# A change to a kernel

A Trainium2 kernel in raw Bass. Each change is traced through the code before it is run; then its result is given, and at the end why.

## The inputs

From the reference program:

~~~python
kernel_name = 'mk_metaformer_d2_conv_nhwc768_r4_4c4161'
~~~

The reference program's inputs, by name, type and shape:

~~~text
x: float32 [8, 16, 16, 192]
L0_conv_qkv_w: float32 [576, 192]
L0_conv_qkv_b: float32 [576]
L0_conv_proj_w: float32 [192, 192]
L0_conv_proj_b: float32 [192]
L0_conv_rel_pos_h: float32 [27, 16]
L0_conv_rel_pos_w: float32 [27, 16]
L0_ffn_in_weight: float32 [768, 192]
L0_ffn_in_bias: float32 [768]
L0_ffn_out_weight: float32 [768, 192]
L1_conv_w1: complex64 [4, 48, 48]
L1_conv_b1: complex64 [4, 48]
L1_conv_w2: complex64 [4, 48, 48]
L1_conv_b2: complex64 [4, 48]
L1_conv_Wb: float32 [192, 192]
L1_conv_bb: float32 [192]
L1_ffn_gate_w: float32 [8, 192]
L1_ffn_w1: float32 [8, 192, 768]
L1_ffn_b1: float32 [8, 768]
L1_ffn_w2: float32 [8, 768, 192]
L1_ffn_b2: float32 [8, 192]
~~~

## The kernel

This version passes the check below. Parts that the changes do not touch are left out, as marked.

~~~python
from contextlib import ExitStack
import concourse.bass as bass
from concourse import mybir
F32 = mybir.dt.float32
BF16 = mybir.dt.bfloat16
I32 = mybir.dt.int32
ALU = mybir.AluOpType
ACT = mybir.ActivationFunctionType
X = mybir.AxisListType.X
ds = bass.ds
P = 128
NIMG = 8
SIDE = 16
TOK = SIDE * SIDE
NTOK = NIMG * TOK
NT = NTOK // P
D = 192
C = 96
WS = 14
WIN = WS * WS
NH = 12
HD = 16
NPAIR = NH // 2
MAINC = WS * SIDE
EDGE = TOK - WIN
PAD0 = P
PAD1 = WIN - PAD0
KBLK = TOK + PAD1
KCOLS = PAD0 + NIMG * KBLK
HALF = 64
KROWS = HALF + 48
AUG = 48
HID = 768
HT = HID // P
FREQ = SIDE * (SIDE // 2 + 1)
FT = FREQ // 2
NE = 8
NTILE = 39
CAP = NTOK + P
FREE = NE * CAP
# ... lines 41 to 46 stand in the diff
MAX_AHEAD = 10
MAX_AT = [range(a, b) for a, b in ((10, 12), (12, 14), (14, 16), (16, 18), (18, 20), (20, 20),
                                   (0, 2), (2, 5), (5, 8), (8, 10))]
MAX_BANKS = (0, 1, 7)
SCORE_BANKS = (2, 3, 4)
# ... lines 52 to 57 stand in the diff
        def sb(name, shape, dt=F32, stack=ctx):
            return stack.enter_context(nc.sbuf_tensor(name, shape, dt))
        def sem(name):
            return ctx.enter_context(nc.semaphore(name))
        def dram(name, shape, dt=F32):
            return nc.dram_tensor(name, shape, dt, kind="Internal").ap()
        ps = ctx.enter_context(nc.psum_tensor("ps", [P, 8, 512], F32))
        q_d = [dram(f"q_d{k}", (D, NTOK), dt) for k, dt in enumerate((F32, BF16))]
        k_d = [dram(f"k_d{k}", (D, KCOLS), dt) for k, dt in enumerate((F32, BF16))]
        rel_d = [[dram(f"rel{r}_d{k}", (NH * WS, NTOK), dt) for r in "hw"] for k, dt in enumerate((F32, BF16))]
# ... lines 68 to 70 left out
        ident = sb("ident", [P, P])
# ... lines 72 to 76 left out
        v_all = sb("v_all", [P, 2 * NIMG + NIMG + 1, D], stack=att)
        vp = sb("vp", [P, 2, 2 * NIMG + NIMG + 1, 2, 32], stack=att)
        qa = sb("qa", [KROWS, 2, NTOK], stack=att)
        qb = sb("qb", [KROWS, 2, NTOK], BF16, stack=att)
        ka = sb("ka", [KROWS, 2, KCOLS], stack=att)
        kb = sb("kb", [KROWS, 2, KCOLS], BF16, stack=att)
# ... lines 83 to 85 left out
        erow = sb("erow", [8, 2, P], stack=att)
        pre = ExitStack()
        qt = sb("qt", [C, 2, NTOK], stack=pre)
# ... lines 89 to 106 stand in the diff
        ot = sb("ot", [P, 2, 512], stack=att)
        ott = sb("ott", [P, 512], stack=att)
        onr = sb("onr", [P, 512], stack=att)
# ... lines 110 to 181 left out
        over_ht = memory(DOWN + 4 * 4 * D, xh_at - 2 * 4 * 4 * DX)
        xs = over_ht("xs", [P, XB, DX])
        wst = over_ht("wst", [P, 2, W1W])
# ... lines 185 to 194 stand in the diff
                 "a_x a_xf a_p1 a_y1 a_p2 a_y2 a_out moe_in xz "
                 "n_stat n_aggr n_var n_sd n_inv g_n g_t g_xt g_ps gchain g_exp g_both g_col g_rank g_run g_slot g_tab sc "
# ... lines 197 to 217 stand in the diff
                    copy(out_[:, :, 4 * WS * j:4 * WS * (j + 1)].rearrange("p b (r w) -> p r b w", r=4),
                         rows[:, :, 0:n].rearrange("p r (b w) -> p r b w", b=NIMG), "relh_ok")
                    copy(out_[:, :, MAINC + 8 * j:MAINC + 8 * (j + 1)].rearrange("p b (r w) -> p r b w", r=4),
                         rows[:, :, n:P].rearrange("p r (b w) -> p r b w", b=NIMG), "relh_ok")
                else:
                    cols = bank.rearrange("p (r b h) -> p r b h", r=4, b=NIMG)
                    full = out_[:, :, 0:MAINC].rearrange("p b (h w) -> p w b h", w=WS)
                    if j < 3:
                        copy(full[:, 4 * j:4 * j + 4], cols, "relw_ok")
# ... lines 227 to 234 stand in the diff
            return slice(e * HALF, e * HALF + AUG)
        @block.sync
        def _(sp):
            for name in from_one:
                sp.sem_inc(s[name], 1)
            def tokens(j):
                sp.dma_start(x[:, 4 * j:4 * j + 4, :], a["xp"].rearrange("t p d -> p t d")[:, 4 * j:4 * j + 4, :]
# ... lines 242 to 284 stand in the diff
                    r = e * HALF
                    sq = s[("lb" if low else "lf") + str(n)]
                    if queries_keys:
                        sp.dma_start(Q[r:r + HD, n, :], q_d[low][ds(HD * e + 2 * HD * p, HD), :]).then_inc(sq, 16)
                        sp.dma_start(K[r:r + HD, n, :], k_d[low][ds(HD * e + 2 * HD * p, HD), :]).then_inc(sq, 16)
                    if positions:
                        for kind in range(2):
                            sp.dma_start(Q[r + HD + WS * kind:r + HD + WS * (kind + 1), n, :],
                                         rel_d[low][kind][ds(WS * e + 2 * WS * p, WS), :]).then_inc(sq, 16)
            def max_rows(p, n):
                sp.wait_ge(s["m_row_ok"], 2 * p + 2)
                for e in range(2):
                    r = e * HALF + AUG - 1
                    row = qa[r:r + 1, n, :].rearrange("o (b t) -> o b t", b=NIMG)[:, :, 0:WIN]
                    sp.dma_start(row, mrow[8 * e:8 * e + 8, n, :]).then_inc(s["m_in"], 16)
                    row = qa[r:r + 1, n, :].rearrange("o (bp par t) -> o bp par t", bp=NIMG // 2, par=2)
# ... lines 301 to 328 stand in the diff
            def store_outputs(p, to_dram):
                sp.wait_ge(s["o_ok"], 1 + 2 * p + 2)
                for par in range(2):
                    for e in range(2):
                        r = HALF * par + 32 * e
                        src = ot[r:r + HD, :, :].rearrange("p k t -> p (k t)").rearrange("p (bp t) -> p bp t", bp=4)
                        if to_dram:
                            dst = o_d[HD * e + 2 * HD * p:HD * e + 2 * HD * p + HD, :]
                        else:
                            first = HD * e + 2 * HD * p - C
                            dst = ao[first:first + HD, 1, :]
                        dst = dst.rearrange("p (bp t) -> p bp t", bp=4)
                        sp.dma_start(dst[:, :, TOK * par:TOK * par + TOK], src).then_inc(s["o_out"], 16)
# ... lines 342 to 354 left out
            for k in range(2):
                sp.wait_ge(s["o_ok"], 1 + 2 * (NPAIR - 1) + k + 1)
                for par in range(2):
                    for e in range(2):
                        r = HALF * par + 32 * e
                        rows = slice(C - 2 * HD + HD * e, C - HD + HD * e)
                        dst = ao[rows, 1, 4 * TOK * k:4 * TOK * (k + 1)].rearrange("p (q par t) -> p q par t", q=2, par=2)
# ... lines 362 to 377 left out
            for e in range(NE):
                first = sp.value_load(next_i[0:1, e:e + 1], min_val=0, max_val=FREE - P)
# ... lines 380 to 382 left out
            def load_rows(j, b, first=None):
                if first is None:
                    first = first_slot_of(j)
                sp.dma_start(xs[:, b, :], xs_d[ds(first, P), :]).then_inc(s[f"xs_in{b}"], 16)
            sp.wait_ge(s["g_tab"], 2)
            firsts = [first_slot_of(j) for j in range(XB)]
# ... lines 389 to 401 left out
        def _(pool):
            done = [0]
            def alone(ins):
# ... lines 405 to 422 stand in the diff
                        vp[0:rows, nbuf, lo:hi, :, 0:HD],
                        v_all[0:rows, lo:hi, ds(p * 32, 32)].rearrange("p k (e d) -> p k e d", e=2)
                    ).then_inc(s["v_pair"], 1)
                    pool.wait_ge(s["v_pair"], p * 2 + (1 if lo == 0 else 2))
# ... lines 427 to 439 stand in the diff
            late_op(nc.gpsimd.memset(xt[C:C + 1, :, :], 1.0))
            for dst, name in ((wproj, "wproj"), (wb, "wb")):
                nc.gpsimd.dma_start(dst[0:C], a[name][0:C]).then_inc(s["w2_in"], 16)
                nc.gpsimd.dma_start(dst[C:C + 1], a[name][C:C + 1]).then_inc(s["w2_in"], 16)
            for dst, name in ((win, "win"), (wout, "wout"), (dft, "dft"), (idft, "idft"), (ab1, "ab1")):
                nc.gpsimd.dma_start(dst[:], a[name]).then_inc(s["w2_in"], 16)
            nc.gpsimd.dma_start(aw1[:, :, 0:2, :], a["aw1"]).then_inc(s["w2_in"], 16)
            nc.gpsimd.dma_start(aw2[:, :, 0, :, :], a["aw2"]).then_inc(s["w2_in"], 16)
            nc.gpsimd.dma_start(aw2[:, :, 1, 1, :], a["aw2"][:, :, 0, :]).then_inc(s["w2_in"], 16)
            nc.gpsimd.dma_start(ab2[:], a["ab2"].broadcast_to([FT, 4 * C])).then_inc(s["w2_in"], 16)
            pool.wait_ge(s["w2_in"], 16 * 13)
            late_op(nc.gpsimd.tensor_scalar(aw1[:, :, 2, :], aw1[:, :, 1, :], -1.0, None, ALU.mult))
            late_op(nc.gpsimd.tensor_scalar(aw2[:, :, 1, 0, :], aw2[:, :, 0, 1, :], -1.0, None, ALU.mult))
            with pool.Fori(0, NPAIR // 2 - 1) as it:
                for nbuf in range(2):
                    pool.wait_ge(s["pv"], 1 + 10 * it + 5 * nbuf + 5)
# ... lines 456 to 470 left out
            for j in range(NTILE):
# ... lines 472 to 474 left out
                if j >= 3:
                    first = pool.value_load(add_wait[0:1, j:j + 1], min_val=16, max_val=16 * NTILE)
# ... lines 477 to 481 left out
                nc.gpsimd.indirect_dma_start(
                    acc, bass.IndirectOffsetOnAxis(ap=place_i[:, j % 2:j % 2 + 1], axis=0), ys[:, j % 2, :], None,
                    compute_op=ALU.add).then_inc(s[f"added{u}"], 16)
# ... lines 485 to 487 left out
        def _(act):
            def copy(dst, src, done):
                nc.scalar.activation(dst, src, ACT.Copy).then_inc(s[done], 1)
# ... lines 491 to 494 left out
            act.wait_ge(s["spare_ok"], 1)
            prepare(ACT.Sqrt)
            parts = [0]
            def deviation(lo, hi):
# ... lines 499 to 528 stand in the diff
                        turn_max(p + 1, 1 - n)
                    act.wait_ge(s["t_ps"], 20 * p + tu + 1)
                    if tu < 4:
                        dst, src = pte[:, tu % 2, tu // 2, :], ps[:, SCORE_BANKS[tu % 3], 0:NIMG * EDGE]
                    else:
                        dst, src = pt[:, (tu - 4) % 8, :], ps[0:98, SCORE_BANKS[tu % 3], 0:2 * WIN]
                    nc.scalar.activation(dst, src, ACT.Exp).then_inc(s["t_exp"], 1)
            def turn_max(p, n):
                act.wait_ge(s["m_turned"], p + 1)
                nc.scalar.activation(mrow[:, n, :], ps[0:16, MAX_BANKS[2], 0:WIN], ACT.Copy).then_inc(s["m_row_ok"], 1)
# ... lines 539 to 546 stand in the diff
            exps(NPAIR - 2, 0, True)
            exps(NPAIR - 1, 1, False)
            def turned_tokens(group):
                act.wait_ge(s["t4"], 1 + group + 1)
                for c in range(2):
                    copy(xt[0:C, c, :], ps[0:C, c, :], "xt4_ok")
            def turned_hidden(group):
                act.wait_ge(s["t4"], 1 + group + 1)
                for c in range(2):
                    copy(xh[:, c, :], ps[:, c, :], "xt4_ok")
            def gelus(it):
                for m in range(HT):
                    act.wait_ge(s["h_ps"], it * (HT // 2) + m // 2 + 1)
                    if m == 0:
                        act.wait_ge(s["f_ps"], 1 + it * 2)
                    nc.scalar.activation(ht[:, m, :], ps[:, 2 + m % 4, :], ACT.Gelu,
                                         bias=win[:, W1W - HT + m:W1W - HT + m + 1]).then_inc(s["h_ok"], 1)
# ... lines 564 to 567 left out
            def rectified(it):
                for k in range(4):
                    act.wait_ge(s["a_p1"], it * 4 + k + 1)
                    nc.scalar.activation(y1[:, k // 2, k % 2, :, :].rearrange("p i f -> p (i f)"),
                                         ps[0:C, 2 + k, 0:2 * FREQ], ACT.Relu,
                                         bias=ab1[:, k // 2, k % 2:k % 2 + 1]).then_inc(s["a_y1"], 1)
# ... lines 574 to 637 left out
        def _(dve):
# ... lines 639 to 645 left out
            def variances(n, lo, hi, eps):
# ... lines 647 to 651 left out
                nc.vector.tensor_scalar(rstd[:, lo:hi], mv[:, lo:hi, 1], eps, None, ALU.add).then_inc(s["var_ok"], 1)
# ... lines 653 to 657 left out
            nc.vector.memset(spare[:], 1.0).then_inc(s["spare_ok"], 1)
# ... lines 659 to 664 left out
            inv_std(0, 4)
            def normal_image(u, t):
# ... lines 667 to 718 stand in the diff
                    e, b = mu % 2, mu // 2
                    dst = negm[0:98, n, 8 * e + b:8 * e + b + 17:16]
                    src = ps[0:98, MAX_BANKS[mu % 3], 0:2 * WIN].rearrange("p (q k) -> p q k", q=2)
                else:
                    e, hb = mu % 2, (mu - 16) // 2
                    dst = nege[:, n, 4 * e + 2 * hb:4 * e + 2 * hb + 2]
                    src = ps[:, MAX_BANKS[mu % 3], :].rearrange("p (q k) -> p q k", q=2)
                nc.vector.tensor_reduce(dst, src, X, ALU.max, negate=True).then_inc(s["m_red"], 1)
            def by_block(t):
                return t.rearrange("p (b c) -> p b c", c=32)
            def sums_out(p, k, step):
                done = 2 * p + k
                if step == 0:
                    dve.wait_ge(s["pv"], 1 + 5 * p + (3, 5)[k])
# ... lines 733 to 741 left out
                else:
                    dve.wait_ge(s["o_nrm"], done + 1)
                    if k == 0:
                        dve.wait_ge(s["o_out"], 1 + 64 * p)
                    nc.vector.transpose(ot[:, k, :], onr[:]).then_inc(s["o_ok"], 1)
            def pair(p, n):
                first = p == 0
# ... lines 749 to 754 left out
                for mu in range(MAX_AHEAD):
                    if p + 2 < NPAIR:
                        maxima(p + 2, n, mu)
# ... lines 758 to 770 stand in the diff
                sums_out(NPAIR - 1, 1, step)
            def carry_wait():
                nc.vector.tensor_copy(carry4[:], ident[0:1, 0:1])
            def onto_residual(t, bank, made, group_tile=None):
                xi = x[:, ds(t, 2), :]
                nc.vector.tensor_tensor(xi, xi, ps[:, bank, 0:2 * D].rearrange("p (k d) -> p k d", k=2), ALU.add
                                        ).then_inc(s["res"], 1)
                dve.wait_ge(s["res"], 1 + made + 1)
                if group_tile is not None:
                    carry_wait()
                for k in range(2):
                    if group_tile is None:
                        stats(t + k)
                    else:
                        nc.vector.bn_stats(st4[:, group_tile + k, :], x[:, ds(t + k, 1), :]).then_inc(s["n_stat"], 1)
# ... lines 786 to 985 left out
        def _(pe):
            mm = nc.tensor.matmul
            def two(dst, lhs, rhs):
# ... lines 989 to 1050 stand in the diff
                        dst = ps[0:84, bank, q * P:(q + 1) * P]
                        if kind == 0:
                            mm(dst[:, 0:NIMG * WS], table, qi[:, :, WS * i:WS * i + WS], start=True, stop=True)
                            last = mm(dst[:, NIMG * WS:P], table, qi[:, :, MAINC + 2 * i:MAINC + 2 * i + 2],
                                      start=True, stop=True)
                        elif i < WS:
                            last = mm(dst, table, qi[:, :, i:MAINC:WS], start=True, stop=True)
# ... lines 1058 to 1064 stand in the diff
                if mu == 2:
                    pe.wait_ge(s["m_row_ok"], 2 * p)
                if mu >= 3:
                    pe.wait_ge(s["m_red"], 20 * p + mu - 2)
                else:
                    pe.wait_ge(s["m_red"], 20 * p)
                if mu < 16:
                    e, b = mu % 2, mu // 2
                    for q in range(2):
                        last = mm(ps[0:98, bank, q * WIN:(q + 1) * WIN],
                                  qb[head(e), n, b * TOK + 98 * q:b * TOK + 98 * q + 98],
                                  kb[head(e), n, key_cols(b):key_cols(b) + WIN], start=True, stop=True)
                else:
                    e, hb = mu % 2, (mu - 16) // 2
                    for k in range(4):
                        b = 4 * hb + k
                        par, q = b % 2, k // 2
                        r = slice(HALF * par, HALF * par + HALF)
                        lhs = qb[head(e), n, b * TOK + TOK - HALF:b * TOK + TOK]
                        mm(ps[r, bank, q * 256:q * 256 + P], lhs, kb[head(e), n, 0:P], start=True, stop=True)
                        last = mm(ps[r, bank, q * 256 + P:q * 256 + 256], lhs,
                                  kb[head(e), n, key_cols(b) + WIN:key_cols(b) + KBLK], start=True, stop=True)
                last.then_inc(s["m_ps"], 1)
# ... lines 1088 to 1148 left out
            def pair(p, n):
                first = p == 0
                for j in range(10):
# ... lines 1152 to 1166 left out
                    for mu in mus[2:]:
                        max_unit(whose, buf, mu)
                    if j in PRODUCT_AT:
# ... lines 1170 to 1186 stand in the diff
                pair(p, p % 2)
            product(NPAIR - 1, 1, 4)
            def project(i, bank):
# ... lines 1190 to 1193 left out
            def turn(src):
# ... lines 1195 to 1197 left out
                last.then_inc(s["t4"], 1)
            pe.wait_ge(s["w2_in"], 16 * 13)
            pe.wait_ge(s["ones_ok"], 4)
            pe.wait_ge(s["ao_in"], 32)
            pe.wait_ge(s["o_out"], 1 + 64 * (NPAIR - 1))
# ... lines 1203 to 1397 left out
def constants():
# ... lines 1399 to 1402 left out
    kconst = np.zeros((32, KCOLS), np.float32)
    def put(col, kh, kw, pens):
        kconst[kh, col] = 1
# ... lines 1406 to 1408 left out
        kconst[31, col] = 1
# ... lines 1410 to 1421 left out
    qconst = np.zeros((4, NIMG, TOK), np.float32)
    for i in range(3):
        qconst[i][:, win == i + 1] = BIG
    qconst = qconst.reshape(4, NTOK)
# ... lines 1426 to 1434 left out
    scan0[:, :, 0] = 0
    free_rows = np.zeros((P, DX), np.float32)
    free_rows[:, D] = NTOK + np.arange(P)
# ... lines 1438 to 1443 stand in the diff
        "rev": np.broadcast_to(np.arange(NE, 0, -1, dtype=np.float32), (P, 4, NE)),
        "step128": np.broadcast_to(P * j, (P, NE, 40)),
# ... lines 1446 to 1455 left out
def chunked(w, bias=None):
    import numpy as np
    n = w.shape[1]
    out = np.zeros((C + (bias is not None), 2, n), np.float32)
    out[:C] = w.reshape(2, C, n).transpose(1, 0, 2)
    if bias is not None:
        out[C, 1] = bias
    return out
def packed(w, b):
    import numpy as np
    cols = w.reshape(D, HT, P)
# ... lines 1467 to 1472 stand in the diff
    out = np.zeros((n * r, n * c), blocks.dtype)
    for i in range(n):
        out[i * r:(i + 1) * r, i * c:(i + 1) * c] = blocks[i]
    return out
def layout(v):
    import numpy as np
# ... lines 1479 to 1485 stand in the diff
        arr[name] = np.stack([diagonal(np.stack([tab[i + WS - 1 - np.arange(WS)].T] * 6)) for i in range(WS)], 1)
    arr["win"] = packed(v["L0_ffn_in_weight"].T, v["L0_ffn_in_bias"])
# ... lines 1488 to 1517 left out
~~~

## The check

Each version is built for the chip and then run in the instruction-level simulator with its race detector on. The run must end, and the outputs must be finite and agree with the reference within bounds. A version can fail by a data race, a semaphore race, a deadlock, NaN or inf, wrong values, a read of memory that it has not written, or a refusal by the build. The simulator fills memory that was never written with NaN and refuses most reads of bytes that still belong to an earlier tile.

## Change 1, to the kernel above

~~~diff
--- before.py
+++ after.py
@@ -41,6 +41,7 @@
 GROUPS = NT // 4
 DX = D + 4
 XB = 4
+WQKV = 6 * D
 W1W = HT * P + HT // 2 * P + HT
 BIG = -1.0e30
 DOWN, UP = 122144, 181376
@@ -52,6 +53,8 @@
 LINKS = 31
 INVERT_AT = 2
 TURN_AT = 6
+REL_BANKS = (0, 4, 2, 2)
+FIRST_MAX_AT = {(2, 2): 2, (2, 3): 4, (3, 0): 7, (3, 1): 10, (3, 2): 13, (3, 3): 16}
 PRODUCT_AT = {3: 0, 4: 1, 6: 2, 8: 3}
 def metaformer(nc, a, out):
     with ExitStack() as ctx:
@@ -89,18 +92,20 @@
         relh = sb("relh", [C, WS, 84], stack=pre)
         relw = sb("relw", [C, WS, 84], stack=pre)
         lowq = sb("lowq", [C, 2, NTOK], BF16, stack=pre)
-        rels = sb("rels", [84, 2, NTOK], stack=pre)
+        rels = sb("rels", [84, 4, NTOK], stack=pre)
+        lowr = sb("lowr", [84, 4, NTOK], BF16, stack=pre)
         proj = ExitStack()
         xn1 = sb("xn1", [P, 2, 2, D], stack=proj)
-        xt1 = sb("xt1", [C + 1, 2, 2, KBLK], stack=proj)
-        pad_x = sb("pad_x", [C + 1, 2, PAD0], stack=proj)
-        wqkv = sb("wqkv", [C + 1, 2, 3 * D], stack=proj)
+        xt1 = sb("xt1", [P, 2, 2, KBLK], stack=proj)
+        wqkv = sb("wqkv", [P, WQKV], stack=proj)
+        bqk = sb("bqk", [C, 4], stack=proj)
+        bks = sb("bks", [C, 2], stack=proj)
+        bv = sb("bv", [P, D], stack=proj)
         kst = sb("kst", [C, 2, 2, KBLK], stack=proj)
         kpad = sb("kpad", [C, 2, PAD0], stack=proj)
         lowk = sb("lowk", [C, 2, 2, KBLK], BF16, stack=proj)
         lowp = sb("lowp", [C, 2, PAD0], BF16, stack=proj)
         proj.close()
-        lowr = sb("lowr", [84, 2, NTOK], BF16, stack=pre)
         pre.close()
         pt = sb("pt", [98, 8, 2 * WIN], stack=att)
         pte = sb("pte", [P, 2, 2, NIMG * EDGE], stack=att)
@@ -185,10 +190,10 @@
         hts = over_ht("hts", [P, 2, HT, P])
         ys = over_ht("ys", [P, 2, D])
         yb = over_ht("yb", [P, D])
-        names = ("spare_ok x_in0 x_in1 x_in2 x_in3 ident_in rel_in w1_in w2_in w3_in "
+        names = ("spare_ok x_in0 x_in1 x_in2 x_in3 ident_in b_in rel_in w1_in w2_in w3_in "
                  "stat_ok aggr_ok var_ok sd_ok rstd_ok ones_ok zero_ok "
                  "n1 t1 xt1_ok q1_ps k1_ps v1_ps q1_ok k1_ok v1_ok k1_out0 k1_out1 q1_out kp_out "
-                 "rel_ps relh_ok relw_ok rel_out0 rel_out1 low_ok k1_low q1_low c_low0 c_low1 "
+                 "rel_ps relh_ok relw_ok rel_out0 rel_out1 low_ok0 low_ok1 low_ok2 low_ok3 k1_low q1_low bks_ok pad_ok "
                  "const_in lb0 lb1 lf0 lf1 v_pair "
                  "m_ps m_red m_turned m_row_ok m_in t_ps t_exp pv o_zero o_tr o_rec o_nrm o_ok o_out o_last0 o_last1 "
                  "ao_in p_ps res n4 t4 xt4_ok h_ps h_ok f_ps "
@@ -197,21 +202,22 @@
                  "tchain free_in res_out "
                  "xs_in0 xs_in1 xs_in2 xs_in3 e_t e_xt e_wc e_h e_g e_y e_yb e_place e_wd e_w e_ys added0 added1")
         s = {n: sem(n) for n in names.split()}
-        from_one = ("xt1_ok q1_ok k1_ok k1_low v1_ok t1 k1_out0 k1_out1 o_ok t_exp pv o_out res t4 f_ps "
+        from_one = ("xt1_ok q1_ok k1_ok v1_ok t1 o_ok t_exp pv o_out res t4 f_ps "
                     "a_x a_y2 a_out e_ys").split()
         block = ctx.enter_context(nc.Block())
         def rel_done(eng, r):
             eng.wait_ge(s[("relh_ok", "relw_ok")[r % 2]], (8, 5)[r % 2] * (r // 2 + 1))
         def keys_stored(eng):
             for k in range(2):
-                eng.wait_ge(s[f"k1_out{k}"], 1 + 16 * 4 * (NIMG // 2))
-            eng.wait_ge(s["kp_out"], 64)
+                eng.wait_ge(s[f"k1_out{k}"], 32 * (NIMG // 2))
+            eng.wait_ge(s["kp_out"], 32)
+            eng.wait_ge(s["q1_out"], 32 * NIMG)
         def rel_copies(eng, copy, r):
             kind = r % 2
-            out_ = rels[:, kind, :].rearrange("p (b t) -> p b t", b=NIMG)
+            out_ = rels[:, r, :].rearrange("p (b t) -> p b t", b=NIMG)
             for j in range(4):
                 eng.wait_ge(s["rel_ps"], 4 * r + j + 1)
-                bank = ps[0:84, 4 * kind + j, :]
+                bank = ps[0:84, REL_BANKS[r] + j, :]
                 if kind == 0:
                     rows = bank.rearrange("p (r x) -> p r x", r=4)
                     n = NIMG * WS
@@ -227,8 +233,6 @@
                     else:
                         copy(full[:, 12:14], cols[:, 0:2], "relw_ok")
                         copy(out_[:, :, MAINC:].rearrange("p b (h w) -> p w b h", w=2), cols[:, 2:4], "relw_ok")
-        def low_rows(n):
-            return (qb[:, n, :], qa[:, n, :]), (kb[:, n, :], ka[:, n, :])
         def key_cols(b):
             return PAD0 + b * KBLK
         def head(e):
@@ -242,43 +246,45 @@
                              ).then_inc(s[f"x_in{j}"], 16)
             tokens(0)
             sp.dma_start(ident[:], a["ident"]).then_inc(s["ident_in"], 16)
-            sp.dma_start(wqkv[0:C], a["wqkv"][0:C]).then_inc(s["w1_in"], 16)
-            sp.dma_start(wqkv[C:C + 1], a["wqkv"][C:C + 1]).then_inc(s["w1_in"], 16)
+            sp.dma_start(wqkv[:], a["wqkv"]).then_inc(s["w1_in"], 16)
+            sp.dma_start(bqk[:], a["bqk"]).then_inc(s["b_in"], 16)
+            sp.dma_start(bv[:], a["bv"].broadcast_to([P, D])).then_inc(s["b_in"], 16)
             for j in range(1, 4):
                 tokens(j)
             sp.dma_start(relh[:], a["relh"]).then_inc(s["rel_in"], 16)
             sp.dma_start(relw[:], a["relw"]).then_inc(s["rel_in"], 16)
-            sp.wait_ge(s["zero_ok"], 8)
-            for n in range(2):
-                for e in range(2):
+            def key_rows(low):
+                return (k_d[low].rearrange("(g c) t -> c g t", g=2), (kst, lowk)[low], (kpad, lowp)[low])
+            sp.wait_ge(s["pad_ok"], 6)
+            for low in range(2):
+                k_out, _, pad = key_rows(low)
+                sp.dma_start(k_out[:, :, 0:PAD0], pad[:]).then_inc(s["kp_out"], 16)
+            for i in range(NIMG):
+                u = i % 2
+                sp.wait_ge(s["k1_low"], i + 1)
+                for low in range(2):
+                    k_out, src, _ = key_rows(low)
+                    sp.dma_start(k_out[:, :, PAD0 + i * KBLK:PAD0 + (i + 1) * KBLK], src[:, u]
+                                 ).then_inc(s[f"k1_out{u}"], 16)
+                sp.wait_ge(s["q1_low"], i + 1)
+                for low, src in enumerate((qt, lowq)):
+                    sp.dma_start(q_d[low].rearrange("(g c) t -> c g t", g=2)[:, :, i * TOK:(i + 1) * TOK],
+                                 src[:, :, i * TOK:(i + 1) * TOK]).then_inc(s["q1_out"], 16)
+                if i < 4:
+                    n, e = i // 2, i % 2
                     sp.dma_start(qa[e * HALF + 44:e * HALF + 48, n, :], a["qconst"]).then_inc(s["const_in"], 16)
                     sp.dma_start(ka[e * HALF + 16:e * HALF + 48, n, :], a["kconst"]).then_inc(s["const_in"], 16)
+                    sp.dma_start(qb[e * HALF + 44:e * HALF + 48, n, :], a["qconst_low"].bitcast(BF16)
+                                 ).then_inc(s["const_in"], 16)
+                    sp.dma_start(kb[e * HALF + 16:e * HALF + 48, n, :], a["kconst_low"].bitcast(BF16)
+                                 ).then_inc(s["const_in"], 16)
             sp.dma_start(xs_d[FREE:, :], a["free_rows"]).then_inc(s["free_in"], 16)
-            with sp.Fori(0, NIMG // 2) as it:
-                for u in range(2):
-                    sp.wait_ge(s["k1_low"], 1 + 2 * it + u + 1)
-                    for gq in range(2):
-                        sp.dma_start(k_d[0][gq * C:(gq + 1) * C, ds(PAD0 + KBLK * u + it * (2 * KBLK), KBLK)],
-                                     kst[:, u, gq, :]).then_inc(s[f"k1_out{u}"], 16)
-                        sp.dma_start(k_d[1][gq * C:(gq + 1) * C, ds(PAD0 + KBLK * u + it * (2 * KBLK), KBLK)],
-                                     lowk[:, u, gq, :]).then_inc(s[f"k1_out{u}"], 16)
-            sp.wait_ge(s["q1_ok"], 1 + NIMG)
-            for gq in range(2):
-                sp.dma_start(q_d[0][gq * C:(gq + 1) * C, :], qt[:, gq, :]).then_inc(s["q1_out"], 16)
-            sp.wait_ge(s["q1_low"], 1)
-            for gq in range(2):
-                sp.dma_start(q_d[1][gq * C:(gq + 1) * C, :], lowq[:, gq, :]).then_inc(s["q1_out"], 16)
-            sp.wait_ge(s["k1_ok"], 1 + NIMG + 1)
-            sp.wait_ge(s["k1_low"], 1 + NIMG + 1)
-            for gq in range(2):
-                sp.dma_start(k_d[0][gq * C:(gq + 1) * C, 0:PAD0], kpad[:, gq, :]).then_inc(s["kp_out"], 16)
-                sp.dma_start(k_d[1][gq * C:(gq + 1) * C, 0:PAD0], lowp[:, gq, :]).then_inc(s["kp_out"], 16)
             def store_rels(r):
                 gq, kind = r // 2, r % 2
                 rel_done(sp, r)
-                sp.dma_start(rel_d[0][kind][gq * 84:(gq + 1) * 84, :], rels[:, kind, :]).then_inc(s[f"rel_out{kind}"], 16)
-                sp.wait_ge(s["low_ok"], r + 1)
-                sp.dma_start(rel_d[1][kind][gq * 84:(gq + 1) * 84, :], lowr[:, kind, :]).then_inc(s[f"rel_out{kind}"], 16)
+                sp.dma_start(rel_d[0][kind][gq * 84:(gq + 1) * 84, :], rels[:, r, :]).then_inc(s[f"rel_out{kind}"], 16)
+                sp.wait_ge(s[f"low_ok{r}"], 1)
+                sp.dma_start(rel_d[1][kind][gq * 84:(gq + 1) * 84, :], lowr[:, r, :]).then_inc(s[f"rel_out{kind}"], 16)
             def load_pair(p, n, low, queries_keys=True, positions=True):
                 Q, K = (qb, kb) if low else (qa, ka)
                 for e in range(2):
@@ -301,28 +307,29 @@
                     sp.dma_start(row[:, :, :, WIN:],
                                  erow[4 * e:4 * e + 4, n, :].rearrange("p (par t) -> p par t", par=2)[:, :, 4:]
                                  ).then_inc(s["m_in"], 16)
-            store_rels(0)
             keys_stored(sp)
-            sp.wait_ge(s["q1_out"], 64)
-            sp.wait_ge(s["c_low0"], 2)
-            sp.wait_ge(s["c_low1"], 2)
             load_pair(0, 0, 1, positions=False)
             load_pair(0, 0, 0, positions=False)
-            sp.wait_ge(s["low_ok"], 2)
-            for e in range(2):
-                for kind in range(2):
+            for kind in range(2):
+                rel_done(sp, kind)
+                sp.wait_ge(s[f"low_ok{kind}"], 1)
+                for e in range(2):
                     first = e * HALF + HD + WS * kind
                     sp.dma_start(qb[first:first + WS, 0, :], lowr[WS * e:WS * e + WS, kind, :]
                                  ).then_inc(s["lb0"], 16)
+                for e in range(2):
+                    first = e * HALF + HD + WS * kind
+                    sp.dma_start(qa[first:first + WS, 0, :], rels[WS * e:WS * e + WS, kind, :]
+                                 ).then_inc(s["lf0"], 16)
+            store_rels(0)
             store_rels(1)
             for k in range(2):
                 sp.wait_ge(s[f"rel_out{k}"], 32)
-            load_pair(0, 0, 0, queries_keys=False)
             load_pair(1, 1, 1)
+            max_rows(0, 0)
+            load_pair(1, 1, 0)
             store_rels(2)
-            max_rows(0, 0)
             store_rels(3)
-            load_pair(1, 1, 0)
             for k in range(2):
                 sp.wait_ge(s[f"rel_out{k}"], 64)
             load_pair(2, 0, 1)
@@ -405,18 +412,8 @@
                 ins.then_inc(s["zero_ok"], 1)
                 done[0] += 1
                 pool.wait_ge(s["zero_ok"], done[0])
-            alone(nc.gpsimd.memset(xt1[:], 0.0))
-            alone(nc.gpsimd.memset(pad_x[:], 0.0))
-            alone(nc.gpsimd.memset(xt1[C:C + 1, :, :, :], 1.0))
-            alone(nc.gpsimd.memset(pad_x[C:C + 1, :, :], 1.0))
+            alone(nc.gpsimd.memset(xt1[:, :, :, TOK:], 0.0))
             alone(nc.gpsimd.memset(vp[:, :, :, :, HD:], 1.0))
-            for n in range(2):
-                alone(nc.gpsimd.memset(ka[:, n, :], 0.0))
-            alone(nc.gpsimd.memset(qa[:], 0.0))
-            pool.wait_ge(s["const_in"], 16 * 8)
-            for k, (dst, src) in enumerate(low_rows(0)):
-                nc.gpsimd.tensor_copy(dst, src).then_inc(s["c_low0"], 1)
-                pool.wait_ge(s["c_low0"], k + 1)
             def values(p, nbuf):
                 for lo, hi, rows in ((0, 2 * NIMG, 98), (2 * NIMG, 3 * NIMG + 1, P)):
                     nc.gpsimd.tensor_copy(
@@ -427,13 +424,15 @@
             pool.wait_ge(s["v1_ok"], 1 + 2 * NIMG + 1)
             values(0, 0)
             values(1, 1)
+            for r in (2, 3):
+                rel_done(pool, r)
+                nc.gpsimd.tensor_copy(lowr[:, r, :], rels[:, r, :]).then_inc(s[f"low_ok{r}"], 1)
             lates = [0]
             def late_op(ins):
                 ins.then_inc(s["ones_ok"], 1)
                 lates[0] += 1
                 pool.wait_ge(s["ones_ok"], lates[0])
             keys_stored(pool)
-            pool.wait_ge(s["q1_out"], 64)
             for k in range(2):
                 pool.wait_ge(s[f"rel_out{k}"], 64)
             late_op(nc.gpsimd.memset(ao[C:C + 1, :, :], 1.0))
@@ -499,30 +498,29 @@
                 parts[0] += 1
                 act.wait_ge(s["var_ok"], parts[0])
                 nc.scalar.activation(rstd[:, lo:hi], rstd[:, lo:hi], ACT.Sqrt).then_inc(s["sd_ok"], 1)
-            act.wait_ge(s["zero_ok"], 4)
             deviation(0, 4)
             def turned_image(i, u):
                 act.wait_ge(s["t1"], 1 + i + 1)
-                copy(xt1[0:C, u, :, 0:TOK], ps[0:C, u, :].rearrange("p (c t) -> p c t", c=2), "xt1_ok")
-            def queries(i, u, first):
+                copy(xt1[:, u, :, 0:TOK], ps[:, u, :].rearrange("p (c t) -> p c t", c=2), "xt1_ok")
+            def queries(i):
                 act.wait_ge(s["q1_ps"], i + 1)
-                copy(qt[:, :, ds(first, TOK)], ps[0:C, 2, :].rearrange("p (g t) -> p g t", g=2), "q1_ok")
+                for gq in range(2):
+                    nc.scalar.activation(qt[:, gq, i * TOK:(i + 1) * TOK], ps[0:C, 2 + gq, 0:TOK], ACT.Identity,
+                                         bias=bqk[:, gq:gq + 1]).then_inc(s["q1_ok"], 1)
+                act.wait_ge(s["q1_ok"], 1 + 2 * i + 2)
+                copy(lowq[:, :, i * TOK:(i + 1) * TOK], qt[:, :, i * TOK:(i + 1) * TOK], "q1_low")
+            act.wait_ge(s["b_in"], 32)
             turned_image(0, 0)
             deviation(4, NT)
-            with act.Fori(0, NIMG // 2 - 1) as it:
-                for u in range(2):
-                    turned_image(2 * it + u + 1, 1 - u)
-                    queries(2 * it + u, u, u * TOK + it * (2 * TOK))
-            turned_image(NIMG - 1, 1)
-            act.wait_ge(s["const_in"], 16 * 8)
-            low = low_rows(1)
-            copy(*low[0], "c_low1")
-            queries(NIMG - 2, 0, (NIMG - 2) * TOK)
-            copy(*low[1], "c_low1")
-            queries(NIMG - 1, 1, (NIMG - 1) * TOK)
-            act.wait_ge(s["q1_ok"], 1 + NIMG)
-            nc.scalar.activation(lowq[:], qt[:], ACT.Copy).then_inc(s["q1_low"], 1)
+            for i in range(NIMG):
+                if i + 1 < NIMG:
+                    turned_image(i + 1, (i + 1) % 2)
+                queries(i)
             rel_copies(act, copy, 1)
+            rel_done(act, 1)
+            copy(lowr[:, 1, :], rels[:, 1, :], "low_ok1")
+            rel_copies(act, copy, 2)
+            rel_copies(act, copy, 3)
             def exps(p, n, more):
                 for tu in range(20):
                     if tu == 2 * TURN_AT and more:
@@ -539,8 +537,6 @@
                 nc.scalar.activation(erow[:, n, :], ps[0:8, MAX_BANKS[2], 2 * P:3 * P], ACT.Copy).then_inc(s["m_row_ok"], 1)
             prepare(ACT.Exp)
             turn_max(0, 0)
-            act.wait_ge(s["rel_out1"], 32)
-            rel_copies(act, copy, 3)
             with act.Fori(0, NPAIR // 2 - 1) as it:
                 for n in range(2):
                     exps(2 * it + n, n, True)
@@ -667,52 +663,45 @@
                 for k in range(2):
                     normal(xn1[:, u, k:k + 1, :], t + k).then_inc(s["n1"], 1)
             normal_image(0, 0)
+            dve.wait_ge(s["b_in"], 32)
+            nc.vector.tensor_scalar(bks[:], bqk[:, 2:4], HD ** -0.5, None, ALU.mult).then_inc(s["bks_ok"], 1)
             normal_image(1, 2)
+            dve.wait_ge(s["bks_ok"], 1)
+            for gq in range(2):
+                nc.vector.tensor_copy(kpad[:, gq, :], bks[:, gq:gq + 1].broadcast_to([C, PAD0])).then_inc(s["pad_ok"], 1)
+                nc.vector.tensor_copy(lowp[:, gq, :], bks[:, gq:gq + 1].broadcast_to([C, PAD0])).then_inc(s["pad_ok"], 1)
+                nc.vector.tensor_copy(kst[:, :, gq, TOK:], bks[:, gq:gq + 1].unsqueeze(2).broadcast_to([C, 2, PAD1])
+                                      ).then_inc(s["pad_ok"], 1)
+            nc.vector.tensor_copy(v_all[:, 3 * NIMG, :], bv[:]).then_inc(s["v1_ok"], 1)
+            dve.wait_ge(s["pad_ok"], 6)
             for j in range(1, 4):
                 first_stats(j)
             variances(1, 4, NT, 1e-6)
             inv_std(4, NT)
-            def keys_values(i, u, outs, t2):
+            def keys_values(i, u):
                 dve.wait_ge(s["k1_ps"], i + 1)
-                dve.wait_ge(s[f"k1_out{u}"], 1 + outs)
-                nc.vector.tensor_scalar(kst[:, u, :, :], ps[0:C, 3:5, 0:KBLK], HD ** -0.5, None, ALU.mult
-                                        ).then_inc(s["k1_ok"], 1)
-                dve.wait_ge(s["k1_ok"], 1 + i + 1)
+                if i >= 2:
+                    dve.wait_ge(s[f"k1_out{u}"], 32 * (i // 2))
+                for gq in range(2):
+                    nc.vector.tensor_scalar(kst[:, u, gq, 0:TOK], ps[0:C, 4 + gq, 0:TOK], bqk[:, 2 + gq:3 + gq], HD ** -0.5,
+                                            ALU.add, ALU.mult).then_inc(s["k1_ok"], 1)
+                dve.wait_ge(s["v1_ps"], 2 * i + 1)
+                nc.vector.tensor_tensor(v_all[0:98, 2 * i:2 * i + 2, :], ps[0:98, 6:8, 0:D],
+                                        bv[0:98].unsqueeze(1).broadcast_to([98, 2, D]), ALU.add).then_inc(s["v1_ok"], 1)
+                dve.wait_ge(s["k1_ok"], 1 + 2 * i + 2)
                 nc.vector.tensor_copy(lowk[:, u], kst[:, u]).then_inc(s["k1_low"], 1)
-                dve.wait_ge(s["v1_ps"], t2 + 1)
-                nc.vector.tensor_copy(v_all[0:98, ds(t2, 2), :],
-                                      ps[0:98, 5, 0:2 * D].rearrange("p (k d) -> p k d", k=2)).then_inc(s["v1_ok"], 1)
-                dve.wait_ge(s["v1_ps"], t2 + 2)
-                nc.vector.tensor_copy(v_all[:, ds(i + 2 * NIMG, 1), :], ps[:, 6:7, 0:D]).then_inc(s["v1_ok"], 1)
-            with dve.Fori(0, NIMG // 2 - 1) as it:
-                for u in range(2):
-                    dve.wait_ge(s["t1"], 1 + 2 * it + u + 1)
-                    normal_image(u, it * 4 + 2 * u + 4)
-                    keys_values(2 * it + u, u, it * 64, it * 4 + 2 * u)
-            for i in (NIMG - 2, NIMG - 1):
-                keys_values(i, i % 2, 64 * (NIMG // 2 - 1), 2 * i)
-            dve.wait_ge(s["k1_ps"], NIMG + 1)
-            nc.vector.tensor_scalar(kpad[:], ps[0:C, 3, 0:2 * PAD0].rearrange("p (g t) -> p g t", g=2), HD ** -0.5, None,
-                                    ALU.mult).then_inc(s["k1_ok"], 1)
-            dve.wait_ge(s["k1_ok"], 1 + NIMG + 1)
-            nc.vector.tensor_copy(lowp[:], kpad[:]).then_inc(s["k1_low"], 1)
-            dve.wait_ge(s["v1_ps"], 2 * NIMG + 1)
-            nc.vector.tensor_copy(v_all[:, 3 * NIMG, :], ps[:, 5, 0:D]).then_inc(s["v1_ok"], 1)
+                dve.wait_ge(s["v1_ps"], 2 * i + 2)
+                nc.vector.tensor_tensor(v_all[:, i + 2 * NIMG, :], ps[:, 6, D:2 * D], bv[:], ALU.add).then_inc(s["v1_ok"], 1)
+            for i in range(NIMG):
+                if i + 2 < NIMG:
+                    dve.wait_ge(s["t1"], 1 + i + 1)
+                    normal_image(i % 2, 2 * i + 4)
+                keys_values(i, i % 2)
             def copy(dst, src, done):
                 nc.vector.tensor_copy(dst, src).then_inc(s[done], 1)
-            def relative(r):
-                if r % 2 == 0:
-                    if r >= 2:
-                        dve.wait_ge(s["rel_out0"], 32)
-                    rel_copies(dve, copy, r)
-                rel_done(dve, r)
-                if r >= 2:
-                    dve.wait_ge(s[f"rel_out{r % 2}"], 32)
-                if r >= 2:
-                    dve.wait_ge(s["lb0"], 128)
-                copy(lowr[:, r % 2, :], rels[:, r % 2, :], "low_ok")
-            for r in range(3):
-                relative(r)
+            rel_copies(dve, copy, 0)
+            rel_done(dve, 0)
+            copy(lowr[:, 0, :], rels[:, 0, :], "low_ok0")
             def maxima(p, n, mu):
                 dve.wait_ge(s["m_ps"], 20 * p + mu + 1)
                 if mu < 16:
@@ -758,13 +747,15 @@
                     step = mu - MAX_AHEAD + 4
                     if step >= 0:
                         sums_out(p, 0, step)
-            nc.vector.memset(onr[:], 0.0).then_inc(s["o_zero"], 1)
             for mu in range(20):
                 maxima(0, 0, mu)
-            dve.wait_ge(s["o_zero"], 1)
-            relative(3)
+            for k in range(2):
+                dve.wait_ge(s[f"rel_out{k}"], 64)
+            keys_stored(dve)
+            nc.vector.memset(onr[:], 0.0).then_inc(s["o_zero"], 1)
             for mu in range(MAX_AHEAD):
                 maxima(1, 1, mu)
+            dve.wait_ge(s["o_zero"], 1)
             for p in range(NPAIR):
                 pair(p, p % 2)
             for step in range(4):
@@ -989,62 +980,62 @@
                 mm(dst, lhs(0)[0:C], rhs(0)[0:C], start=True, stop=False)
                 return mm(dst, lhs(1), rhs(1), start=False, stop=True)
             pe.wait_ge(s["ident_in"], 16)
-            pe.wait_ge(s["zero_ok"], 4)
             def turn_image(i, u, first=False):
                 pe.wait_ge(s["n1"], 2 * i + 2)
                 if not first:
                     pe.wait_ge(s["xt1_ok"], i)
                 for k in range(2):
                     for c in range(2):
-                        last = nc.tensor.transpose(ps[0:C, u, c * TOK + k * P:c * TOK + (k + 1) * P],
-                                                   xn1[:, u, k, c * C:(c + 1) * C], ident[:])
+                        last = nc.tensor.transpose(ps[:, u, c * TOK + k * P:c * TOK + (k + 1) * P],
+                                                   xn1[:, u, k, 64 * c:64 * c + P], ident[:])
                 last.then_inc(s["t1"], 1)
+            def halves(q):
+                return slice(64 * q, 64 * q + 64)
             def project_image(i, u):
                 pe.wait_ge(s["xt1_ok"], 1 + i + 1)
-                pe.wait_ge(s["q1_ok"], 1 + i)
-                for gq in range(2):
-                    last = two(ps[0:C, 2, gq * TOK:(gq + 1) * TOK], lambda c: wqkv[:, c, gq * C:(gq + 1) * C],
-                               lambda c: xt1[:, u, c, 0:TOK])
-                last.then_inc(s["q1_ps"], 1)
-                pe.wait_ge(s["k1_ok"], 1 + i)
-                for gq in range(2):
-                    last = two(ps[0:C, 3 + gq, 0:KBLK], lambda c: wqkv[:, c, D + gq * C:D + (gq + 1) * C],
-                               lambda c: xt1[:, u, c, :])
-                last.then_inc(s["k1_ps"], 1)
-                pe.wait_ge(s["v1_ok"], 1 + 2 * i)
-                for k in range(2):
-                    last = two(ps[0:98, 5, k * D:(k + 1) * D], lambda c: xt1[:, u, c, 98 * k:98 * k + 98],
-                               lambda c: wqkv[:, c, 2 * D:])
+                for kind, ready in enumerate(("q1_ok", "k1_ok")):
+                    pe.wait_ge(s[ready], 1 + 2 * i)
+                    w = 3 * C * kind
+                    out_ = [ps[0:C, 2 + 2 * kind + q, 0:TOK] for q in range(2)]
+                    for q in range(2):
+                        mm(out_[q], wqkv[:, w + q * C:w + (q + 1) * C], xt1[:, u, 1 - q, 0:TOK], start=True, stop=False)
+                    for q in range(2):
+                        last = mm(out_[q], wqkv[halves(q), w + 2 * C:w + 3 * C], xt1[halves(q), u, q, 0:TOK],
+                                  start=False, stop=True)
+                    last.then_inc(s[("q1_ps", "k1_ps")[kind]], 1)
+                w = 6 * C
+                pe.wait_ge(s["v1_ok"], 1 + 1 + 2 * i)
+                out_ = [ps[0:98, 6 + q, 0:D] for q in range(2)]
+                for q in range(2):
+                    mm(out_[q], xt1[:, u, 1 - q, 98 * q:98 * q + 98], wqkv[:, w + q * D:w + (q + 1) * D],
+                       start=True, stop=False)
+                for q in range(2):
+                    last = mm(out_[q], xt1[halves(q), u, q, 98 * q:98 * q + 98], wqkv[halves(q), w + 2 * D:w + 3 * D],
+                              start=False, stop=True)
                 last.then_inc(s["v1_ps"], 1)
-                two(ps[:, 6, 0:D], lambda c: xt1[:, u, c, WIN:KBLK], lambda c: wqkv[:, c, 2 * D:]
-                    ).then_inc(s["v1_ps"], 1)
+                mm(ps[:, 6, D:2 * D], xt1[:, u, 1, WIN:KBLK], wqkv[:, w:w + D], start=True, stop=False)
+                mm(ps[:, 6, D:2 * D], xt1[halves(0), u, 0, WIN:KBLK], wqkv[halves(0), w + 2 * D:w + 3 * D],
+                   start=False, stop=True).then_inc(s["v1_ps"], 1)
             turn_image(0, 0, first=True)
-            pe.wait_ge(s["w1_in"], 32)
-            with pe.Fori(0, NIMG // 2 - 1) as it:
-                for u in range(2):
-                    turn_image(2 * it + u + 1, 1 - u)
-                    project_image(2 * it + u, u)
-            turn_image(NIMG - 1, 1)
-            for i in (NIMG - 2, NIMG - 1):
+            pe.wait_ge(s["w1_in"], 16)
+            pe.wait_ge(s["zero_ok"], 1)
+            for i in range(NIMG):
+                if i + 1 < NIMG:
+                    turn_image(i + 1, (i + 1) % 2)
                 project_image(i, i % 2)
-            pe.wait_ge(s["k1_ok"], 1 + NIMG)
-            for gq in range(2):
-                last = two(ps[0:C, 3, gq * PAD0:(gq + 1) * PAD0], lambda c: wqkv[:, c, D + gq * C:D + (gq + 1) * C],
-                           lambda c: pad_x[:, c, :])
-            last.then_inc(s["k1_ps"], 1)
-            pe.wait_ge(s["v1_ok"], 1 + 2 * NIMG)
-            two(ps[:, 5, 0:D], lambda c: pad_x[:, c, :], lambda c: wqkv[:, c, 2 * D:]).then_inc(s["v1_ps"], 1)
             pe.wait_ge(s["rel_in"], 32)
-            pe.wait_ge(s["q1_ok"], 1 + NIMG)
-            pe.wait_ge(s["k1_ok"], 1 + NIMG + 1)
-            pe.wait_ge(s["v1_ok"], 1 + 2 * NIMG + 1)
-            def relative(r):
+            pe.wait_ge(s["q1_ok"], 1 + 2 * NIMG)
+            pe.wait_ge(s["k1_ok"], 1 + 2 * NIMG)
+            pe.wait_ge(s["v1_ok"], 1 + 1 + 2 * NIMG)
+            rel_freed = {2: ((0, 8), (0, 8), (1, 1), (1, 2)), 3: ((2, 2), (2, 4), (2, 6), (2, 8))}
+            def relative(r, between=None):
                 gq, kind = r // 2, r % 2
                 qi = qt[:, gq, :].rearrange("p (b t) -> p b t", b=NIMG)
                 for j in range(4):
-                    bank = 4 * kind + j
-                    if r >= 2:
-                        rel_done(pe, r - 2)
+                    bank = REL_BANKS[r] + j
+                    if r in rel_freed:
+                        of, copies = rel_freed[r][j]
+                        pe.wait_ge(s[("relh_ok", "relw_ok")[of % 2]], (8, 5)[of % 2] * (of // 2) + copies)
                     for q in range(4):
                         i = 4 * j + q
                         table = (relw if kind else relh)[:, i % WS, :]
@@ -1058,7 +1049,9 @@
                         else:
                             last = mm(dst, table, qi[:, :, MAINC + i - WS:TOK:2], start=True, stop=True)
                     last.then_inc(s["rel_ps"], 1)
-            for r in range(3):
+                    if between is not None:
+                        between(r, j)
+            for r in range(2):
                 relative(r)
             def max_unit(p, n, mu):
                 bank = MAX_BANKS[mu % 3]
@@ -1170,17 +1163,25 @@
                         if PRODUCT_AT[j] == 0:
                             pe.wait_ge(s["o_tr"], 2 * p)
                         product(p, n, PRODUCT_AT[j])
-            pe.wait_ge(s["const_in"], 16 * 8)
-            pe.wait_ge(s["lb0"], 128)
-            for r in (1, 2):
-                rel_done(pe, r)
-            for mu in range(20):
+            firsts = [0]
+            def first_maxima(r, j):
+                if (r, j) in FIRST_MAX_AT:
+                    if firsts[0] == 0:
+                        for k in range(2):
+                            rel_done(pe, k)
+                        pe.wait_ge(s["const_in"], 16 * 16)
+                        pe.wait_ge(s["lb0"], 128)
+                    while firsts[0] < FIRST_MAX_AT[r, j]:
+                        max_unit(0, 0, firsts[0])
+                        firsts[0] += 1
+            for r in (2, 3):
+                relative(r, first_maxima)
+            for mu in range(firsts[0], 20):
                 max_unit(0, 0, mu)
             max_turn(0, 0)
-            pe.wait_ge(s["m_row_ok"], 2)
-            relative(3)
             pe.wait_ge(s["lb1"], 128)
-            rel_done(pe, 3)
+            for r in (2, 3):
+                rel_done(pe, r)
             for mu in range(MAX_AHEAD):
                 max_unit(1, 1, mu)
             for p in range(NPAIR):
@@ -1438,6 +1439,7 @@
     return {
         "ident": np.eye(P, dtype=np.float32),
         "kconst": kconst, "qconst": qconst,
+        "kconst_low": low_words(kconst), "qconst_low": low_words(qconst),
         "dft": dft.reshape(2, P, 2 * FREQ).transpose(1, 0, 2),
         "idft": idft.reshape(2, FT, 2, TOK).transpose(1, 0, 2, 3),
         "tri": np.triu(np.ones((P, P), np.float32), 1),
@@ -1467,6 +1469,13 @@
     full = [cols[64:, m] if m % 2 == 0 else cols[:P, m] for m in range(HT)]
     half = [np.concatenate([cols[:64, m], cols[P:, m + 1]]) for m in range(0, HT, 2)]
     return np.concatenate(full + half + [b.reshape(HT, P).T], 1)
+def halved(even, odd):
+    import numpy as np
+    return np.concatenate([even[64:], odd[:P], np.concatenate([even[:64], odd[P:]])], 1)
+def low_words(z):
+    import numpy as np
+    bits = (np.ascontiguousarray(z, np.float32).view(np.uint32) >> 16).astype(np.uint16)
+    return bits.view(np.int32)
 def diagonal(blocks):
     import numpy as np
     n, r, c = blocks.shape
@@ -1479,7 +1488,11 @@
     order = window_order()
     arr = dict(constants())
     arr["xp"] = v["x"].reshape(NIMG, TOK, D)[:, order].reshape(NT, P, D)
-    arr["wqkv"] = chunked(v["L0_conv_qkv_w"].T, v["L0_conv_qkv_b"])
+    wt, qkv_b = v["L0_conv_qkv_w"].T, v["L0_conv_qkv_b"]
+    wv = wt[:, 2 * D:]
+    arr["wqkv"] = np.concatenate([halved(wt[:, i:i + C], wt[:, i + C:i + 2 * C]) for i in (0, D)] + [halved(wv, wv)], 1)
+    arr["bqk"] = qkv_b[:2 * D].reshape(4, C).T
+    arr["bv"] = qkv_b[2 * D:].reshape(1, D)
     arr["wproj"] = chunked(v["L0_conv_proj_w"].T, v["L0_conv_proj_b"])
     for name, key in (("relh", "L0_conv_rel_pos_h"), ("relw", "L0_conv_rel_pos_w")):
         tab = v[key]
~~~

### Trace

**Step 1. The hunks, in order.**
- Constants: `WQKV = 1152`, `REL_BANKS = (0, 4, 2, 2)`, `FIRST_MAX_AT`.
- SBUF: `rels` and `lowr` get 4 slots; `lowr` moves ahead of `proj`; `xt1` has 128 partitions; `pad_x` goes; `bqk`, `bks`, `bv` are new.
- Semaphores: `b_in`, `low_ok0..3`, `bks_ok`, `pad_ok` added; `k1_low`, `k1_out0/1` start at 0.
- `keys_stored` and `rel_copies`: new counts, slot `r`, banks from `REL_BANKS`.
- SP: stores per image; constants by DMA into `qa`, `ka`, `qb`, `kb`; no wait on `zero_ok`; pair 0 positions come from `rels`/`lowr`.
- Pool: memsets of `ka`, `qa`, `pad_x` removed; copies `lowr` 2 and 3.
- ACT: biased queries from banks 2 and 3; rel copies 1, 2, 3.
- DVE: pads from `bks`; keys from banks 4, 5; values from banks 6, 7; `onr` memset moved.
- PE: split contraction; first maxima interleaved with `relative(2)`, `relative(3)`.
- Host: `halved`, `low_words`.

**Step 2. Are rows of `qa`/`ka`/`qb`/`kb` left unwritten without the memsets?** `head(e)` covers 48 rows. Q: 0–15 queries, 16–29 and 30–43 positions, 44–47 `qconst`. K: 0–15 keys, 16–47 `kconst`. All 48 rows are written over full width. `const_in`: 4 trips × 4 DMAs × 16 = 256 = `16 * 16`.

**Step 3. Counts.** `k1_out{u}`: 4 images × 2 DMAs = 128 = `32 * 4`. `kp_out` 32. `q1_out` 8 × 32 = 256. `lb0`: 4 query/key DMAs plus 4 position DMAs = 128; `lf0` likewise 128. `q1_ok`, `k1_ok` end at 17; `v1_ok` ends at 1 + 1 + 16 = 18 on PE's wait. Pool's `v1_ok >= 1 + 2 * NIMG + 1` is 18 too. DVE rewrites `kst[:, u]` at image 2 after `k1_out0 >= 32`, at image 7 after `k1_out1 >= 96`; only that slot's stores have been issued by then, so each threshold is a full count.

**Step 4. Split contraction.** Chunk 0 holds features 0–127, chunk 1 features 64–191. For q = 0: `even[64:]` against chunk 1, then `even[:64]` against chunk 0 rows 0–63. For q = 1: `odd[:P]` against chunk 0, then `odd[P:]` against chunk 1 rows 64–127, features 128–191. Both sums cover 192 features once. The two half-row matmuls target different banks (2/3, 4/5, 6/7), so row tiles do not share a bank. Widths: 288 + 288 + 576 = 1152.

**Step 5. Bank 6 in `project_image`.** The main values go to `ps[0:98, 6 + q, 0:D]`, and the last of them does `last.then_inc(s["v1_ps"], 1)`. The next PE lines, with no wait between, are `mm(ps[:, 6, D:2 * D], ...)` twice. On DVE, `dve.wait_ge(s["v1_ps"], 2 * i + 1)` releases `tensor_tensor(..., ps[0:98, 6:8, 0:D], ...)`. For i = 0, `v1_ps` reaches 1, DVE may read bank 6 columns 0–191 on partitions 0–97, while PE writes bank 6 columns 192–383 on partitions 0–127; that write only completes at `v1_ps` = 2. Is anything else ordering them? DVE's earlier waits in `keys_values` are `k1_ps >= i + 1` and `k1_out`, both satisfied without the edge matmul. PE waits for nothing from DVE before the edge matmul except `v1_ok >= 2 + 2i`, which concerns the previous image. Earlier the two lived in banks 5 and 6. The Trainium skill, "PSUM — Partial Sum Buffer", states that a TensorE write and a VectorE read on one bank and quadrant collide even at disjoint columns. All four quadrants are touched by both. The pair is unordered for every image, 0 through 7.

**Step 6. Accumulation bits in bank 6.** The main group has finished on PE before the edge group's `start=True`, which clears bits and not data. The values survive; the fault of step 5 is the concurrent access only.

**Step 7. The pad copies on DVE.** `kpad`, `lowp`, `kst[:, :, gq, TOK:]` read `bks` after `bks_ok >= 1`; `pad_ok >= 6` guards both SP's store and the later `lowk` copy of the whole `kst[:, u]`. PAD1 = 68 columns are written once per slot and kept. Edge value rows past TOK come from zeroed `xt1[:, :, :, TOK:]` (`zero_ok >= 1`) plus `bv`, which is the bias, as the reference padding needs.

**Step 8. Query banks.** PE rewrites banks 2, 3 for image i after `q1_ok >= 1 + 2i`; image 1 needs 3, both activations of image 0. `q1_ps` fires after both banks. The `lowq` copy waits `q1_ok >= 2i + 3`. Closed by those waits.

**Step 9. Rel banks.** `relative(0)` takes banks 0–3, `relative(1)` 4–7. `relative(2)` takes 2–5: j = 0, 1 wait `relh_ok >= 8`; j = 2 waits `relw_ok >= 1` (bank 4 copied), j = 3 `relw_ok >= 2` (bank 5). `relative(3)` waits `relh_ok >= 10, 12, 14, 16` for banks 2–5. Can `relh_ok` be met by mixed increments, now that ACT makes 9–16? ACT's first needs `rel_ps >= 9`, which follows `relh_ok >= 8`, so DVE's eight come first. Maxima use banks 0, 1, 7 after `rel_done` for 0 and 1, disjoint from 2–5.

**Step 10. Deadlock in the interleave?** `lb0 >= 128` needs `keys_stored`, `low_ok0` (DVE, before its maxima) and `low_ok1` (ACT, before `rel_copies(act, copy, 2)`); none depends on later PE work. `max_unit` waits on `m_red` from DVE, which is free. SP's `max_rows(0, 0)` needs ACT's `turn_max(0, 0)`, after copies 2 and 3, which PE supplies. DVE waits `rel_out >= 64` only after pair 0's maxima. No cycle shows.

**Step 11. Reused bytes.** `pt` and `pte` lie over `qt`, `lowq`, `rels`. `exps` writes them after `t_ps`, and SP now issues `store_rels(2)` and `(3)` after `max_rows(0, 0)`. Pool's values and PE's score waits may or may not cover this; the deciding lines 1088–1166 are left out. `onr`'s memset follows `rel_out >= 64` and `keys_stored`. SBUF grows by 16 KiB in `rels` and 16 KiB by `lowr` standing beside `proj`; the total cannot be formed from the printed lines.

**Step 12. Weighing.** The bank 6 pair of step 5 lacks an ordering edge on every image and is met at image 0, before any attention work. The reuse question of step 11 comes later and is not decided by the printed lines; a space refusal would come earlier but is not shown. The run is expected to stop on a PSUM bank conflict between PE's edge matmul and DVE's read of `ps[0:98, 6:8, 0:D]`.

Verdict before the run: it fails with a data race (chance of passing: 14 in 100).

### Result

The version failed with a data race.

~~~text
PsumBankConflict: PSUM bank conflict (core 0): DVE READ(ps) and the earlier PE WRITE(ps) both use PSUM bank 6, partitions 0-31, and nothing orders them: the earlier instruction is PE instruction #21 and engine DVE is only synchronized with PE instructions through #20.
Prior Instruction I-4040 :  PE Matmult out=[dt.float32@ps_set+3264:[[4096, 128], [1, 192]]] in=[dt.float32@wqkv_set+576:[[1152, 128], [1, 192]], dt.float32@xt1_set+520:[[1296, 128], [1, 128]]] start_tensor_calc=True stop_tensor_calc=False tile_size=(128, 128) tile_position=(0, 0) 
Current Instruction I-2273 : DVE TensorTensor wait:S[v1_ps]>=1 out=[dt.float32@v_all_set:[[4800, 98], [1, 384]]] in=[dt.float32@ps_set+3072:[[4096, 98], [512, 2], [1, 192]], dt.float32@bv_set:[[192, 98], [0, 2], [1, 192]]] op=AluOpType.add  update:S[v1_ok]++1
~~~

## Trying a fix

Step 5 found this: PE instruction #21, the edge matmul into bank 6, is unordered with DVE's `tensor_tensor` released by `v1_ps>=1`. The read needs the image's second increment, `2 * i + 2`; waiting there on DVE avoids an extra wait on PE.

~~~diff
--- before.py
+++ after.py
@@ -686,5 +686,5 @@
                     nc.vector.tensor_scalar(kst[:, u, gq, 0:TOK], ps[0:C, 4 + gq, 0:TOK], bqk[:, 2 + gq:3 + gq], HD ** -0.5,
                                             ALU.add, ALU.mult).then_inc(s["k1_ok"], 1)
-                dve.wait_ge(s["v1_ps"], 2 * i + 1)
+                dve.wait_ge(s["v1_ps"], 2 * i + 2)
                 nc.vector.tensor_tensor(v_all[0:98, 2 * i:2 * i + 2, :], ps[0:98, 6:8, 0:D],
                                         bv[0:98].unsqueeze(1).broadcast_to([98, 2, D]), ALU.add).then_inc(s["v1_ok"], 1)
~~~

Both value groups are complete before DVE reads bank 6, and PE's next write there waits for `v1_ok >= 2 + 2 * i`, which needs both DVE reads of the previous image. PE's edge matmuls wait for nothing from DVE in that image, so no cycle arises. The remaining risk is a hidden fault later: `lf0` transfers now read `rels` directly, and the Pool's reuse of bytes does not name `lf0`. That overlap rests on left-out lines. Chance of passing: 62 in 100.

The patched version passed the check.

The run confirms that the first conflict is gone and that the simulator shows no other; the patched version was not run on a chip. The patch cures the fault. It gives up only the overlap of the value add, and of the `lowk` copy behind it, with the edge matmuls. The later `dve.wait_ge(s["v1_ps"], 2 * i + 2)` is now redundant. A PE wait for `v1_ok >= 3 + 2 * i` before the edge matmuls is another place. The `lf0` risk was a guess at left-out lines.

## Why change 1 failed

The rule comes from the Trainium skill, "PSUM — Partial Sum Buffer": a TensorE write and a VectorE read in one bank and quadrant collide even at disjoint columns. On a chip this raises an error status and the reader mostly gets wrong data whenever the two overlap (not run). In the original kernel, separate banks protected the pair: main values in bank 5, edge values in bank 6.

The trace in hindsight. Step 5 decided it. One premise of step 5 is false, without effect on its conclusion: besides `v1_ok`, PE also waits for DVE through `n1` and through `k1_ok >= 1 + 2i`, but neither wait follows DVE's read of bank 6 for the same image. Step 11's list of bytes under `pt` and `pte` does not fit the printed shapes: the two take 12,544 + 7,680 = 20,224 bytes per partition, while `qt` and `relh`, the first two tensors of the freed stack, take 16,384 + 4,704 = 21,088, so if the freed space is refilled in order they lie over `qt` and `relh`, not over `lowq` or `rels`. Step 11 also left the SBUF total unformed; the run reached the simulator, so the build accepted the space. The patched version leaves the allocations and the place of `store_rels(2)` and `store_rels(3)` as they were, so the checker found no race in that reuse; this settles nothing about the chip.

To carry over. When a change reassigns PSUM banks so that two matmul groups share one bank and a 32-partition quadrant, check whether the first group's semaphore frees a VectorE or ScalarE access while TensorE still writes the second group there; disjoint columns do not separate them.
